# Transformer layer: rotary decay-masked attention, SiLU-gated feed-forward, Hadamard-rotated W2

A Trainium2 kernel in raw Bass, and a series of changes to it. Each change is traced through the code, then its result is given.

Four sequences are handled as two halves of 512 tokens, and the attention runs as 16 units, one per half and pair of heads, with the next half's normalisation and projections filled in between. Most fp32 operands are split into a high and a low float32r part: ScalarE writes the high copy, VectorE or GpSimd subtracts it to get the low one, and TensorE forms three products of two such operands. Weights pass through a ring of three slots in `w_raw`, loaded by DMA, and projections take PSUM banks in the fixed order of the list `LIN`, eight at first and then two by turns. Each engine has its own instruction queue; cumulative semaphore counts such as `lin_full`, `swapped`, `rope_hi`, `mask_done` and `shift_done` are all that orders one engine against another.

## The inputs

The reference program's inputs, by name, type and shape:

~~~text
L0_attn_x: float32 [4, 256, 256]
L0_attn_wq: float32 [2048, 256]
L0_attn_wk: float32 [512, 256]
L0_attn_wv: float32 [512, 256]
L0_attn_wo: float32 [256, 2048]
L0_ffn_W1: float32 [1024, 256]
L0_ffn_W2: float32 [256, 1024]
L0_ffn_W3: float32 [1024, 256]
~~~

## The kernel

This version passes the check below. Parts that the changes do not touch are left out, as marked.

~~~python
from contextlib import ExitStack
import numpy as np
import concourse.bass as bass
from concourse import mybir
F32 = mybir.dt.float32
F32R = mybir.dt.float32r
ALU = mybir.AluOpType
ACT = mybir.ActivationFunctionType
P = 128
D = 256
KD = D // P
SEQ = 256
NSEQ = 4
HALVES = 2
TOK = NSEQ * SEQ // HALVES
BH = TOK // SEQ
TT = TOK // P
HEADS = 16
KVH = 4
PAIRS = HEADS // 2
PPG = PAIRS // KVH
HID = 1024
HT = HID // P
EPS = 1e-5
UNITS = HALVES * PAIRS
CH = 1024
AT_K, AT_V, AT_Q, AT_O = 0, CH, 2 * CH, 6 * CH
W_COLS = 10 * CH
AT_W2 = AT_K
AT_FF = AT_Q
CHUNKS = [("wv", 0, AT_V), ("wq", 0, AT_Q), ("wk", 0, AT_K), ("wq", 1, AT_Q + CH), ("wo", 0, AT_O),
          ("wq", 2, AT_Q + 2 * CH), ("wo", 1, AT_O + CH), ("wq", 3, AT_Q + 3 * CH), ("wo", 2, AT_O + 2 * CH),
          ("wo", 3, AT_O + 3 * CH),
          ("w1", 0, AT_FF), ("w3", 0, AT_FF + CH), ("w1", 1, AT_FF + 2 * CH), ("w3", 1, AT_FF + 3 * CH),
          ("w2", 0, AT_W2), ("w2", 1, AT_W2 + CH)]
CHUNK_NO = {(w, i): n for n, (w, i, _) in enumerate(CHUNKS)}
SLOTS = 3
FIRST_CHUNKS = 5
FIRST = ((2, 0, D), (1, 0, D), (1, D, 2 * D))
FIRST_OF = {n: at for n, _, at in FIRST}
WARM_FIRST, WARM_NEXT = 13, 1
LOW_ON_DVE = (0, 3, 5, 7)
START = [("X", 0, k) for k in range(KD)] + [("K", 0, 0), ("Q", 0, 0), ("Q", 0, 1), ("V", 0, 0), ("V", 0, 1), ("V", 0, 2), ("V", 0, 3), ("Q", 0, 2), ("Q", 0, 3)]
def queries(u):
    c, p = divmod(u + 2, PAIRS)
    return [("Q", c, 2 * p), ("Q", c, 2 * p + 1)] if u + 2 < UNITS else []
def key(u):
    c, p = divmod(u + 2, PAIRS)
    return [("K", c, p // PPG)] if u + 2 < UNITS and p % PPG == 0 else []
def values(u):
    return [("V", 1, t) for t in range(TT)] if u == PAIRS else []
def turned(u):
    c, p = divmod(u, PAIRS)
    return [("X", c + 1, k) for k in range(KD)] if p == PAIRS - 3 else []
STATS_AT = {3: (0,), 4: (1, 2, 3), 8: (0,), 9: (1, 2), 10: (3,)}
SHIFT_AT, APPLY_AT = (5, 11), (5, 12)
def norm_part(u):
    tiles = STATS_AT.get(u, ())
    return u // PAIRS + 1, tiles, TT - 1 in tiles
def unit_chunk(u):
    if u < PAIRS:
        return FIRST_CHUNKS + u if FIRST_CHUNKS + u < CHUNK_NO[("w1", 0)] else None
    return {9: CHUNK_NO[("w1", 0)], 11: CHUNK_NO[("w3", 0)],
            12: CHUNK_NO[("w1", 1)], 13: CHUNK_NO[("w3", 1)]}.get(u)
LIN = START + [i for u in range(UNITS) for i in values(u)[:2] + queries(u) + values(u)[2:] + key(u) + turned(u)]
LIN_NO = {item: n for n, item in enumerate(LIN)}
ROPE = [i for i in LIN if i[0] in "KQ"]
ROPE_NO = {item: n for n, item in enumerate(ROPE)}
V_NO = {item: n for n, item in enumerate(i for i in LIN if i[0] == "V")}
X_NO = {item: n for n, item in enumerate(i for i in LIN if i[0] == "X")}
SUM_ON_DVE = (0, 1, 2, 3)
ROPE_LOW_ON_DVE = (0, 1, 2, 3)
S_FIRST0, S_SECOND, S_FIRST1 = range(3)
S_OF_SEQ = (S_FIRST0, S_FIRST1)
W2_TILES = 4
def build(nc, x, wk, wv, wq, wo, w1, w3, w2, cos, sin, decay, ident, hadamard, out):
    dram = {"wk": wk, "wv": wv, "wq": wq, "wo": wo, "w1": w1, "w3": w3, "w2": w2}
    with ExitStack() as ctx:
        def sb(name, shape, dt=F32):
            return ctx.enter_context(nc.sbuf_tensor(name, shape, dt))
        def sem(name):
            return ctx.enter_context(nc.semaphore(name))
        w_hi = sb("w_hi", [P, W_COLS], F32R)
        w_lo = sb("w_lo", [P, W_COLS], F32R)
        w_raw = sb("w_raw", [P, SLOTS, CH])
        x_sb = sb("x_sb", [P, HALVES * TT, D])
# ... lines 87 to 97 left out
        p_lo = sb("p_lo", [P, 3, TOK], F32R)
        o_hi = sb("o_hi", [P, BH, 2, SEQ], F32R)
        o_lo = sb("o_lo", [P, BH, 2, SEQ], F32R)
        cos_sb = sb("cos_sb", [P, SEQ])
        sin_sb = sb("sin_sb", [P, SEQ])
# ... lines 103 to 112 left out
        bank = [ctx.enter_context(nc.psum_tensor(f"bank{i}", [P, 512], F32)) for i in range(8)]
# ... lines 114 to 156 left out
        def wait_low_weights(engine, n):
            on_dve = sum(m <= n for m in LOW_ON_DVE)
            if n in LOW_ON_DVE:
                engine.wait_ge(w_lo_dve, on_dve)
            else:
                engine.wait_ge(w_lo_pool, n + 1 - on_dve)
        def wait_rope_sum(engine, r):
            on_dve = sum(m <= r for m in SUM_ON_DVE)
            if r in SUM_ON_DVE:
                engine.wait_ge(rope_sum_dve, on_dve)
            else:
                engine.wait_ge(rope_sum_pool, r + 1 - on_dve)
        def wait_rope_low(engine, r):
            on_dve = sum(m <= r for m in ROPE_LOW_ON_DVE)
            if r in ROPE_LOW_ON_DVE:
                engine.wait_ge(rope_lo_dve, on_dve)
            else:
                engine.wait_ge(rope_lo_pool, r + 1 - on_dve)
        def lin_bank(n):
            return bank[n] if n < len(bank) else bank[n % 2]
        def rope_dst(item):
            kind, _, n = item
            if kind == "K":
                return k_hi[:, n % 2, :], k_lo[:, n % 2, :]
            return q_hi[:, n // 2 % 2, n % 2, :], q_lo[:, n // 2 % 2, n % 2, :]
        def w2_part(w, m):
            return w[:, AT_W2 + m * 512:AT_W2 + (m + 1) * 512]
        def w2_tile(w, h):
            return w[:, AT_W2:AT_W2 + 2 * CH].rearrange("p (c a d) -> p c a d", c=2, a=HT)[:, :, h, :]
        @block.sync
        def _(sp):
            def load_first(i):
                n, a, b = FIRST[i]
                w, j, _ = CHUNKS[n]
                sp.dma_start(w_raw[:, n % SLOTS, a:b], dram[w][j][:, a:b]).then_inc(first_loaded[i], 16)
            def load_chunk(n):
                if n >= SLOTS:
                    wait_low_weights(sp, n - SLOTS)
                w, i, _ = CHUNKS[n]
                a = FIRST_OF.get(n, 0)
                sp.dma_start(w_raw[:, n % SLOTS, a:], dram[w][i][:, a:]).then_inc(w_loaded[n % SLOTS], 16)
            def load_x(i):
                sp.dma_start(x_sb[:, 2 * i:2 * i + 2, :], x[i]).then_inc(x_loaded[i], 16)
            def load_decay(i):
                sp.dma_start(decay_sb[:, 4 * i:4 * i + 4, :], decay[i]).then_inc(decay_loaded[i], 16)
# ... lines 202 to 228 left out
        def _(pe):
            def product(o, a_hi, a_lo, b_hi, b_lo, first, last, shared=False):
                pe.matmul(o, a_hi, b_hi, start=first, stop=False, skip_group_check=shared)
                pe.matmul(o, a_hi, b_lo, start=False, stop=False, skip_group_check=shared)
                return pe.matmul(o, a_lo, b_hi, start=False, stop=last, skip_group_check=shared)
            def lin_wait(item):
                n = LIN_NO[item]
                if n >= len(bank):
                    pe.wait_ge(lin_free, (n - 2 if n >= len(bank) + 2 else n - len(bank)) + 1)
                return lin_bank(n)
            def transpose_norm(dst, full, i, k):
                for t in range(TT):
                    if i == 3:
                        pe.wait_ge(xn_dve, 3 + t + 1)
                    else:
                        pe.wait_ge(xn_act, 1 + TT * (i - 1) + t + 1)
                    last = pe.transpose(dst[:, t * P:(t + 1) * P], xn[:, t, k * P:(k + 1) * P], ident_sb[:])
                last.then_inc(full, 1)
            def turn_first(b):
                o = lin_bank(LIN_NO[("X", 0, b)])
                for t in (2 * b, 2 * b + 1):
                    if t == 3:
                        pe.wait_ge(xn_act, 1)
                    else:
                        pe.wait_ge(xn_dve, t + 1)
                    for k in range(KD):
                        at = k * SEQ + t % 2 * P
                        last = pe.transpose(o[:, at:at + P], xn[:, t, k * P:(k + 1) * P], ident_sb[:])
                last.then_inc(lin_full, 1)
            def warm(times):
                for _ in range(times):
                    pe.matmul(bank[7][:], o_hi[:, 0, 0, 0:P], o_hi[:, 0, :, :], start=True, stop=True)
            def turn(i, k):
                transpose_norm(lin_wait(("X", i, k)), lin_full, i, k)
# ... lines 263 to 294 left out
            def project_values(c, t):
                o = lin_wait(("V", c, t))
                pe.wait_ge(lin_free, LIN_NO[("X", c, KD - 1)] + 1)
                wait_low_weights(pe, CHUNK_NO[("wv", 0)])
                for k in range(KD):
                    a, b = slice(t * P, (t + 1) * P), slice(AT_V + k * 512, AT_V + (k + 1) * 512)
                    last = product(o[:], xt_hi[:, k, a], xt_lo[:, k, a], w_hi[:, b], w_lo[:, b],
                                   k == 0, k == KD - 1)
                last.then_inc(lin_full, 1)
# ... lines 304 to 324 left out
            def attend(u, b):
                c, p = divmod(u, PAIRS)
                g = p // PPG
                pe.wait_ge(p_lo_done, 3 * u + (S_FIRST1 if b else S_SECOND) + 1)
                pe.wait_ge(lin_free, LIN_NO[("V", c, 2 * b + 1)] + 1)
                if 2 * u + b:
# ... lines 331 to 336 left out
                product(second, v_hi[:, 2 * b + 1, g, :], v_lo[:, 2 * b + 1, g, :],
                        p_hi[:, S_SECOND, a], p_lo[:, S_SECOND, a], False, True).then_inc(o_full, 1)
            def project_out(u, b):
                c, p = divmod(u, PAIRS)
                pe.wait_ge(o_lo_done, 2 * u + b + 1)
                wait_low_weights(pe, CHUNK_NO[("wo", p // 2)])
                if c and p == 0:
                    pe.wait_ge(x2_done, BH * (c - 1) + b + 1)
                for h in range(2):
                    w = slice(AT_O + (2 * p + h) * D, AT_O + (2 * p + h + 1) * D)
                    for t in range(2):
                        a = slice(t * P, (t + 1) * P)
                        last = product(y_bank[b][:, t * D:(t + 1) * D], o_hi[:, b, h, a], o_lo[:, b, h, a],
                                       w_hi[:, w], w_lo[:, w], p == 0 and h == 0 and t == 0,
                                       p == PAIRS - 1 and h == 1 and t == 1, shared=True)
                if p == PAIRS - 1:
                    last.then_inc(y_full, 1)
            def up(c, h):
# ... lines 355 to 364 left out
                for j in range(2):
                    at = AT_FF + (h // 4 * 2 + j) * CH + h % 4 * KD * P
                    for k in range(KD):
                        a = slice(at + k * P, at + (k + 1) * P)
                        last = product(up_bank[n % 2][j][:], w_hi[:, a], w_lo[:, a], xt_hi[:, k, :], xt_lo[:, k, :],
                                       k == 0, k == KD - 1)
                last.then_inc(up_full, 1)
            def transform(m):
                pe.wait_ge(w2_lo_done, m // 2 + 1)
                if m == 0:
                    pe.wait_ge(had_done, 1)
                    pe.wait_ge(p_lo_done, 3 * UNITS)
                elif m == 1:
                    pe.wait_ge(o_lo_done, 2 * UNITS)
                else:
                    pe.wait_ge(t_free, m - 1)
                pe.matmul(t_bank[m % 2][:], had[:], w2_part(w_hi, m), start=True, stop=False)
                pe.matmul(t_bank[m % 2][:], had[:], w2_part(w_lo, m), start=False, stop=True).then_inc(t_full, 1)
            def down(c, h, tiles):
                pe.wait_ge(hid_lo_done, c * HT + h + 1)
                for t in tiles:
                    if h == 0 and c:
                        pe.wait_ge(out_done, t + 1)
                    elif h == 0 and t == 0:
                        pe.wait_ge(x2_done, HALVES * BH)
                        pe.wait_ge(t_free, W2_TILES)
                    elif h == 0 and t == 2:
                        pe.wait_ge(t_free, W2_TILES + KD)
                    a = slice(t * P, (t + 1) * P)
                    last = product(down_bank[t][:, 0:D], hid_hi[:, h, a], hid_lo[:, h, a],
                                   w2_tile(w_hi, h), w2_tile(w_lo, h), h == 0, h == HT - 1)
                    if h == HT - 1:
                        last.then_inc(down_full, 1)
            def fill(items):
                for item in items:
                    if item[0] == "X":
                        turn(*item[1:])
                    elif item[0] == "V":
                        project_values(*item[1:])
                    else:
                        project(item)
# ... lines 406 to 414 left out
            project_part(("Q", 0, 0), 1)
            fill(START[4:10])
            for u in range(UNITS + 1):
                if u < UNITS:
                    scores(u, S_FIRST0)
                    scores(u, S_SECOND)
                if u == 0:
                    fill(START[10:])
                if u == UNITS:
                    up(0, 2)
# ... lines 425 to 428 left out
                if u < UNITS:
                    fill(values(u)[:1])
                    scores(u, S_FIRST1)
                    fill(values(u)[1:2] + queries(u))
                if u:
                    project_out(u - 1, 0)
                if u in (UNITS - 2, UNITS - 1):
                    up(0, u - UNITS + 2)
                if u < UNITS:
                    fill(values(u)[2:3])
                    attend(u, 0)
                    fill(values(u)[3:] + key(u) + turned(u))
            up(0, 3)
            project_out(UNITS - 1, 1)
# ... lines 443 to 447 left out
            for k in range(KD):
                pe.wait_ge(t_free, W2_TILES - KD + k + 1)
                transpose_norm(t_bank[k], t_full, 3, k)
            for tiles in ((0, 1), (2, 3)):
                for h in range(HT):
                    down(0, h, tiles)
            for h in range(HT + 3):
                if h < HT:
# ... lines 456 to 459 left out
        def _(act):
            def high_first(i):
                n, a, b = FIRST[i]
                at = CHUNKS[n][2]
                act.wait_ge(first_loaded[i], 16)
                act.activation(w_hi[:, at + a:at + b], w_raw[:, n % SLOTS, a:b], ACT.Copy).then_inc(first_hi, 1)
            def high_weights(n):
                _, _, at = CHUNKS[n]
                a = FIRST_OF.get(n, 0)
                act.wait_ge(w_loaded[n % SLOTS], 16 * (n // SLOTS + 1))
                if n >= CHUNK_NO[("w1", 0)]:
                    i = (at - AT_Q) // CH
                    act.wait_ge(lin_full, LIN_NO[("Q", 1, 4 * i + 3)] + 1)
                act.activation(w_hi[:, at + a:at + CH], w_raw[:, n % SLOTS, a:], ACT.Copy).then_inc(w_hi_done, 1)
            def high_x(i, k):
                n = LIN_NO[("X", i, k)]
                act.wait_ge(lin_full, n + 1)
                act.activation(xt_hi[:, k, :], lin_bank(n)[:], ACT.Copy).then_inc(x_hi_done, 1)
            def high_x_first(b):
                n = LIN_NO[("X", 0, b)]
                act.wait_ge(lin_full, n + 1)
                act.activation(xt_hi[:, :, b * SEQ:(b + 1) * SEQ], lin_bank(n)[:].rearrange("p (k t) -> p k t", k=KD),
                               ACT.Copy).then_inc(x_hi_done, 1)
            def norm_apply(i, tiles):
                half = i % HALVES
                act.wait_ge(shift_done, i + 1)
                if i:
                    act.wait_ge(lin_full, LIN_NO[("X", i - 1, KD - 1)] + 1)
                for t in tiles:
                    act.activation(xn[:, t, :], x_sb[:, half * TT + t, :], ACT.Identity, bias=shift[:, t:t + 1],
                                   scale=rstd[:, t:t + 1]).then_inc(xn_act, 1)
            def high_v(c, t):
                n = LIN_NO[("V", c, t)]
                act.wait_ge(lin_full, n + 1)
                act.activation(v_hi[:, t, :, :].rearrange("p g e -> p (g e)"), lin_bank(n)[:],
                               ACT.Copy).then_inc(v_hi_done, 1)
            def swap(item):
                n, r = LIN_NO[item], ROPE_NO[item]
                act.wait_ge(lin_full, n + 1)
                if r >= 2:
                    wait_rope_sum(act, r - 2)
                h = P // 2
                act.activation(rope_b[0:h, r % 2, :], lin_bank(n)[h:P], ACT.Copy)
                act.activation(rope_b[h:P, r % 2, :], lin_bank(n)[0:h], ACT.Copy).then_inc(swapped, 1)
            def high_rope(item):
                r = ROPE_NO[item]
                wait_rope_sum(act, r)
                act.activation(rope_dst(item)[0], qk[:, r % 2, :], ACT.Copy).then_inc(rope_hi, 1)
            def high_p(u, s):
                n = 3 * u + s
                act.wait_ge(mask_done, n + 1)
                if u:
                    act.wait_ge(o_full, 2 * u - (s == S_FIRST0))
                act.activation(p_hi[:, s, :], s_bank[s][:], ACT.Copy).then_inc(p_hi_done, 1)
            def high_o(u, b):
                act.wait_ge(o_full, 2 * u + b + 1)
                act.activation(o_hi[:, b, :, :].rearrange("p h t -> p (h t)"), o_bank[:],
                               ACT.Copy).then_inc(o_hi_done, 1)
            def silu(n):
                act.wait_ge(up_full, n + 1)
                if n >= 2:
                    act.wait_ge(hid_done, n - 1)
                act.activation(rope_a[:, n % 2, :], up_bank[n % 2][0][:], ACT.Silu).then_inc(silu_done, 1)
            def high_hid(n):
                act.wait_ge(hid_done, n + 1)
                if n < 4:
                    act.wait_ge(o_full, 2 * UNITS - 1 + n // 2)
                act.activation(hid_hi[:, n % HT, :], rope_b[:, n % 2, :], ACT.Copy).then_inc(hid_hi_done, 1)
            def high_w2(dc):
                _, _, at = CHUNKS[CHUNK_NO[("w2", dc)]]
                act.wait_ge(fly_done, 3 * (dc + 1))
                act.activation(w_hi[:, at:at + CH], xn_flat, ACT.Copy).then_inc(w2_hi_done, 1)
            def high_t(m):
                act.wait_ge(t_full, m + 1)
                dst = w2_part(w_hi, m) if m < W2_TILES else xt_hi[:, m - W2_TILES, :]
                act.activation(dst, t_bank[m % 2][:], ACT.Copy).then_inc(t_hi_done, 1)
            def fill(*lists):
                for items in lists:
                    for item in items:
                        if item[0] == "X":
                            high_x(*item[1:])
                        elif item[0] == "V":
                            high_v(*item[1:])
                        else:
                            swap(item)
            act.dma_start(ident_sb[:], ident).then_inc(ident_loaded, 16)
            act.dma_start(x_sb[:, 2:4, :], x[1]).then_inc(x_loaded[1], 16)
            high_first(0)
            high_first(1)
            high_x_first(0)
            norm_apply(0, (3,))
            high_first(2)
            high_x_first(1)
            high_weights(0)
            high_weights(1)
            swap(("K", 0, 0))
            swap(("Q", 0, 0))
            high_rope(("K", 0, 0))
            swap(("Q", 0, 1))
            high_rope(("Q", 0, 0))
            high_v(0, 0)
            high_rope(("Q", 0, 1))
            high_weights(2)
            high_v(0, 1)
            high_v(0, 2)
            high_v(0, 3)
            swap(("Q", 0, 2))
            high_weights(3)
            high_p(0, S_FIRST0)
            high_p(0, S_SECOND)
            swap(("Q", 0, 3))
            high_rope(("Q", 0, 2))
            high_rope(("Q", 0, 3))
            high_weights(4)
            for u in range(UNITS):
                if u:
                    before = queries(u - 1)
                    fill(key(u - 1) + turned(u - 1))
                    for item in before[:1]:
                        high_rope(item)
                    high_p(u, S_FIRST0)
                    for item in before[1:]:
                        high_rope(item)
                    high_o(u - 1, 1)
                    high_p(u, S_SECOND)
                if u in APPLY_AT:
                    norm_apply(u // PAIRS + 1, range(2))
                fill(values(u)[:2] + queries(u)[:1])
                for item in key(u - 1) if u else []:
                    high_rope(item)
                fill(queries(u)[1:])
                high_p(u, S_FIRST1)
                if u in (UNITS - 2, UNITS - 1):
                    silu(u - UNITS + 2)
                fill(values(u)[2:3])
                high_o(u, 0)
                fill(values(u)[3:])
                if unit_chunk(u) is not None:
                    high_weights(unit_chunk(u))
                if u in APPLY_AT:
                    norm_apply(u // PAIRS + 1, range(2, TT))
            high_hid(0)
            high_hid(1)
            high_w2(0)
            silu(2)
            high_o(UNITS - 1, 1)
            high_hid(2)
            act.wait_ge(had_loaded, 16)
            act.activation(had[:], had_raw[:], ACT.Copy).then_inc(had_done, 1)
            silu(3)
            high_hid(3)
            high_w2(1)
            for n in range(4, HALVES * HT):
                silu(n)
                if n == 6:
                    high_t(2)
                    high_t(3)
                high_hid(n)
                if n == 4:
                    high_t(0)
                    high_t(1)
                if n == 7:
                    high_t(4)
                    high_t(5)
            for n in (5, 7):
                act.wait_ge(out_done, n + 1)
                act.dma_start(out[n], x_sb[:, n, :]).then_inc(stored, 16)
        @block.gpsimd
        def _(pool):
            def inverse_deviation(n, t):
                pool.wait_ge(eps_done, n + 1)
                pool.tensor_tensor(rstd[:, t], var_eps[:, t], minus_half[:, t], ALU.pow).then_inc(rstd_done, 1)
            def rope_add(item):
                r = ROPE_NO[item]
                pool.wait_ge(rope_parts, r + 1)
                if r >= 2:
                    wait_rope_low(pool, r - 2)
                pool.tensor_tensor(qk[:, r % 2, :], rope_a[:, r % 2, :], rope_b[:, r % 2, :],
                                   ALU.add).then_inc(rope_sum_pool, 1)
            def low_rope(item):
                r = ROPE_NO[item]
                hi, lo = rope_dst(item)
                pool.wait_ge(rope_hi, r + 1)
                pool.tensor_tensor(lo, qk[:, r % 2, :], hi.bitcast(F32), ALU.subtract).then_inc(rope_lo_pool, 1)
            def low_weights(n):
                _, _, at = CHUNKS[n]
                a = FIRST_OF.get(n, 0)
                pool.wait_ge(w_hi_done, n + 1)
                pool.tensor_tensor(w_lo[:, at + a:at + CH], w_raw[:, n % SLOTS, a:],
                                   w_hi[:, at + a:at + CH].bitcast(F32), ALU.subtract).then_inc(w_lo_pool, 1)
# ... lines 650 to 653 left out
                else:
                    pool.wait_ge(w_loaded[n % SLOTS], 16 * (n // SLOTS + 1))
                    if dc:
                        pool.wait_ge(w2_lo_done, dc)
                    else:
                        pool.wait_ge(lin_full, LIN_NO[("X", 2, KD - 1)] + 1)
                src, dst = w_raw[:, n % SLOTS, :], xn_flat
                if step == 1:
                    src, dst = dst, src
                s, d = (a.rearrange("p (m two r) -> p m two r", m=1 << step, two=2) for a in (src, dst))
                pool.tensor_tensor(d[:, :, 0, :], s[:, :, 0, :], s[:, :, 1, :], ALU.add)
                pool.tensor_tensor(d[:, :, 1, :], s[:, :, 0, :], s[:, :, 1, :], ALU.subtract).then_inc(fly_done, 1)
            pool.memset(minus_half[:], -0.5).then_inc(half_set, 1)
            pool.memset(o_hi[:, 0, :, :].bitcast(F32), 0.0).then_inc(zeroed, 1)
            pool.wait_ge(half_set, 1)
            inverse_deviation(0, slice(0, 2))
            inverse_deviation(1, slice(2, TT))
            low_weights(1)
            low_weights(2)
            rope_add(("Q", 0, 3))
            low_rope(("Q", 0, 3))
            low_weights(4)
            for u in range(UNITS):
                if u:
                    before = queries(u - 1)
                    for item in before[:1]:
                        low_rope(item)
                    if u in SHIFT_AT:
                        inverse_deviation(u // PAIRS + 2, slice(0, TT))
                    for item in key(u - 1):
                        rope_add(item)
                    for item in before[1:] + key(u - 1):
                        low_rope(item)
                for item in queries(u):
                    rope_add(item)
                if unit_chunk(u) is not None and unit_chunk(u) not in LOW_ON_DVE:
                    low_weights(unit_chunk(u))
                if u >= UNITS - 2:
                    for step in range(3):
                        butterfly(u - UNITS + 2, step)
            inverse_deviation(4, slice(0, TT))
        @block.vector
        def _(dve):
            def tile_stats(i, t):
                half = i % HALVES
                if i >= HALVES:
                    dve.wait_ge(x2_done, BH * half + t // 2 + 1)
                else:
                    dve.wait_ge(x_loaded[BH * half + t // 2], 16)
                if i:
                    dve.wait_ge(mv_done, TT * i)
                dve.bn_stats(stats[:, t, :], x_sb[:, half * TT + t, :]).then_inc(stats_done, 1)
            def tile_mean(i, t):
                dve.wait_ge(stats_done, TT * i + t + 1)
                dve.bn_aggr(mean_var[:, t, :], stats[:, t, :]).then_inc(mv_done, 1)
            def add_eps(i, t):
                dve.wait_ge(mv_done, TT * i + t.stop)
                dve.tensor_scalar(var_eps[:, t], mean_var[:, t, 1], EPS, None, ALU.add).then_inc(eps_done, 1)
            def norm_variance(i):
                for t in range(TT):
                    tile_mean(i, t)
                add_eps(i, slice(0, TT))
            def norm_shift(i, t):
                dve.wait_ge(rstd_done, i + 2)
                if i:
                    dve.wait_ge(xn_act, 1 + TT * (i - 1))
                dve.scalar_tensor_tensor(shift[:, t], mean_var[:, t, 0], -1.0, rstd[:, t], ALU.mult,
                                         ALU.mult).then_inc(shift_done, 1)
            def norm_apply(i, tiles):
                half = i % HALVES
                dve.wait_ge(rstd_done, i + 2 if i or tiles[0] >= 2 else 1)
                if i:
                    dve.wait_ge(lin_full, LIN_NO[("X", i - 1, KD - 1)] + 1)
                if i == 3:
                    dve.wait_ge(w2_lo_done, 2)
                for t in tiles:
                    dve.tensor_scalar(xn[:, t, :], x_sb[:, half * TT + t, :], mean_var[:, t, 0:1], rstd[:, t:t + 1],
                                      ALU.subtract, ALU.mult).then_inc(xn_dve, 1)
            def low_first(i):
                n, a, b = FIRST[i]
                at = CHUNKS[n][2]
                dve.wait_ge(first_hi, i + 1)
                dve.tensor_tensor(w_lo[:, at + a:at + b], w_raw[:, n % SLOTS, a:b],
                                  w_hi[:, at + a:at + b].bitcast(F32), ALU.subtract).then_inc(first_lo, 1)
            def low_weights(n):
                _, _, at = CHUNKS[n]
                dve.wait_ge(w_hi_done, n + 1)
                dve.tensor_tensor(w_lo[:, at:at + CH], w_raw[:, n % SLOTS, :], w_hi[:, at:at + CH].bitcast(F32),
                                  ALU.subtract).then_inc(w_lo_dve, 1)
            def low_x(i, k):
                n = LIN_NO[("X", i, k)]
                dve.wait_ge(x_hi_done, X_NO[("X", i, k)] + 1)
                dve.tensor_tensor(xt_lo[:, k, :], lin_bank(n)[:], xt_hi[:, k, :].bitcast(F32),
                                  ALU.subtract).then_inc(lin_free, 1)
            def low_x_first(b):
                n = LIN_NO[("X", 0, b)]
                i = slice(b * SEQ, (b + 1) * SEQ)
                dve.wait_ge(x_hi_done, b + 1)
                dve.tensor_tensor(xt_lo[:, :, i], lin_bank(n)[:].rearrange("p (k t) -> p k t", k=KD),
                                  xt_hi[:, :, i].bitcast(F32), ALU.subtract).then_inc(lin_free, 1)
            def low_v(c, t):
                n = LIN_NO[("V", c, t)]
                dve.wait_ge(v_hi_done, V_NO[("V", c, t)] + 1)
                dve.tensor_tensor(v_lo[:, t, :, :].rearrange("p g e -> p (g e)"), lin_bank(n)[:],
                                  v_hi[:, t, :, :].rearrange("p g e -> p (g e)").bitcast(F32),
                                  ALU.subtract).then_inc(lin_free, 1)
            def rotate(item):
                n, r = LIN_NO[item], ROPE_NO[item]
                dve.wait_ge(swapped, r + 1)
                if r >= 2:
                    wait_rope_sum(dve, r - 2)
                src, a, b = (m.rearrange("p (b t) -> p b t", b=BH)
                             for m in (lin_bank(n)[:], rope_a[:, r % 2, :], rope_b[:, r % 2, :]))
                c, s = (tb[:].unsqueeze(1).broadcast_to([P, BH, SEQ]) for tb in (cos_sb, sin_sb))
                dve.tensor_tensor(a, src, c, ALU.mult).then_inc(lin_free, 1)
                dve.tensor_tensor(b, b, s, ALU.mult).then_inc(rope_parts, 1)
            def rope_add(item):
                r = ROPE_NO[item]
                dve.wait_ge(rope_parts, r + 1)
                if r >= 2:
                    wait_rope_low(dve, r - 2)
                dve.tensor_tensor(qk[:, r % 2, :], rope_a[:, r % 2, :], rope_b[:, r % 2, :],
                                  ALU.add).then_inc(rope_sum_dve, 1)
            def low_rope(item):
                r = ROPE_NO[item]
                hi, lo = rope_dst(item)
                dve.wait_ge(rope_hi, r + 1)
                dve.tensor_tensor(lo, qk[:, r % 2, :], hi.bitcast(F32), ALU.subtract).then_inc(rope_lo_dve, 1)
            def mask(u, s):
                c, p = divmod(u, PAIRS)
                n = 3 * u + s
                dve.wait_ge(s_full, n + 1)
                if c == 0 and p % 2 == 0:
                    dve.wait_ge(decay_loaded[p // 2], 16)
                table = decay_sb[:, 2 * p:2 * p + 2, :]
                src = s_bank[s][:].rearrange("p (h t) -> p h t", h=2)
                if s == S_SECOND:
                    table = table[:, :, 0:P].unsqueeze(1).broadcast_to([P, BH, 2, P])
                    src = s_bank[s][:].rearrange("p (b h t) -> p b h t", b=BH, h=2)
                dve.tensor_tensor(src, src, table, ALU.mult).then_inc(mask_done, 1)
            def low_p(u, s):
                n = 3 * u + s
                dve.wait_ge(p_hi_done, n + 1)
                dve.tensor_tensor(p_lo[:, s, :], s_bank[s][:], p_hi[:, s, :].bitcast(F32),
                                  ALU.subtract).then_inc(p_lo_done, 1)
            def low_o(u, b):
                dve.wait_ge(o_hi_done, 2 * u + b + 1)
                dve.tensor_tensor(o_lo[:, b, :, :].rearrange("p h t -> p (h t)"), o_bank[:],
                                  o_hi[:, b, :, :].rearrange("p h t -> p (h t)").bitcast(F32),
                                  ALU.subtract).then_inc(o_lo_done, 1)
            def add_attention(c, b):
                dve.wait_ge(y_full, BH * c + b + 1)
                tiles = x_sb[:, c * TT + 2 * b:c * TT + 2 * b + 2, :]
                dve.tensor_tensor(tiles, y_bank[b][:].rearrange("p (t d) -> p t d", t=2), tiles,
                                  ALU.add).then_inc(x2_done, 1)
            def hidden(n):
                dve.wait_ge(silu_done, n + 1)
                if n >= 2:
                    dve.wait_ge(hid_lo_done, n - 1)
                dve.tensor_tensor(rope_b[:, n % 2, :], up_bank[n % 2][1][:], rope_a[:, n % 2, :],
                                  ALU.mult).then_inc(hid_done, 1)
            def low_hid(n):
                dve.wait_ge(hid_hi_done, n + 1)
                dve.tensor_tensor(hid_lo[:, n % HT, :], rope_b[:, n % 2, :], hid_hi[:, n % HT, :].bitcast(F32),
                                  ALU.subtract).then_inc(hid_lo_done, 1)
            def low_w2(dc):
                _, _, at = CHUNKS[CHUNK_NO[("w2", dc)]]
                dve.wait_ge(w2_hi_done, dc + 1)
                dve.tensor_tensor(w_lo[:, at:at + CH], xn_flat, w_hi[:, at:at + CH].bitcast(F32),
                                  ALU.subtract).then_inc(w2_lo_done, 1)
            def low_t(m):
                dve.wait_ge(t_hi_done, m + 1)
                if m < W2_TILES:
                    dst, hi = w2_part(w_lo, m), w2_part(w_hi, m)
                else:
                    dst, hi = xt_lo[:, m - W2_TILES, :], xt_hi[:, m - W2_TILES, :]
                dve.tensor_tensor(dst, t_bank[m % 2][:], hi.bitcast(F32), ALU.subtract).then_inc(t_free, 1)
            def finish(n):
                dve.wait_ge(down_full, n + 1)
                dve.tensor_tensor(x_sb[:, n, :], down_bank[n % TT][:, 0:D], x_sb[:, n, :],
                                  ALU.add).then_inc(out_done, 1)
            def fill(*lists):
                for items in lists:
                    for item in items:
                        if item[0] == "X":
                            low_x(*item[1:])
                        elif item[0] == "V":
                            low_v(*item[1:])
                        else:
                            rotate(item)
            for b in range(BH):
                for t in (2 * b, 2 * b + 1):
                    tile_stats(0, t)
                for t in (2 * b, 2 * b + 1):
                    tile_mean(0, t)
                add_eps(0, slice(2 * b, 2 * b + 2))
            low_first(0)
            norm_apply(0, (0,))
            norm_apply(0, (1,))
            low_first(1)
            norm_shift(0, slice(3, TT))
            norm_apply(0, (2,))
            low_x_first(0)
            low_first(2)
            low_x_first(1)
            low_weights(0)
            dve.wait_ge(tables_loaded, 32)
            rotate(("K", 0, 0))
            rope_add(("K", 0, 0))
            rotate(("Q", 0, 0))
            low_rope(("K", 0, 0))
            rope_add(("Q", 0, 0))
            rotate(("Q", 0, 1))
            low_rope(("Q", 0, 0))
            rope_add(("Q", 0, 1))
            low_rope(("Q", 0, 1))
            fill(START[5:9])
            mask(0, S_FIRST0)
            mask(0, S_SECOND)
            low_p(0, S_FIRST0)
            low_weights(3)
            rotate(("Q", 0, 2))
            rope_add(("Q", 0, 2))
            rotate(("Q", 0, 3))
            low_rope(("Q", 0, 2))
            low_p(0, S_SECOND)
            for u in range(UNITS):
                if u in SHIFT_AT:
                    norm_shift(u // PAIRS + 1, slice(0, TT))
                if u:
                    mask(u, S_FIRST0)
                    mask(u, S_SECOND)
                    fill(key(u - 1) + turned(u - 1))
                    low_p(u, S_FIRST0)
                    low_o(u - 1, 1)
                    low_p(u, S_SECOND)
                fill(values(u)[:1])
                mask(u, S_FIRST1)
                if u == PAIRS + 1:
                    add_attention(0, 1)
                fill(values(u)[1:2] + queries(u))
                if u in (UNITS - 2, UNITS - 1):
                    hidden(u - UNITS + 2)
                fill(values(u)[2:3])
                low_o(u, 0)
                low_p(u, S_FIRST1)
                if u == PAIRS:
                    add_attention(0, 0)
                fill(values(u)[3:])
                if unit_chunk(u) in LOW_ON_DVE:
                    low_weights(unit_chunk(u))
                i, tiles, whole = norm_part(u)
                for t in tiles:
                    tile_stats(i, t)
                if whole:
                    norm_variance(i)
            low_hid(0)
            low_hid(1)
            low_w2(0)
            hidden(2)
            low_o(UNITS - 1, 1)
            add_attention(1, 0)
            low_hid(2)
            hidden(3)
            low_hid(3)
            add_attention(1, 1)
            for t in range(TT):
                tile_stats(3, t)
            norm_variance(3)
            hidden(4)
            low_w2(1)
            low_hid(4)
            low_t(0)
            low_t(1)
            hidden(5)
            low_hid(5)
            norm_apply(3, range(TT))
            hidden(6)
            low_t(2)
            low_t(3)
            low_hid(6)
            hidden(7)
            low_hid(7)
            low_t(4)
# ... lines 938 to 945 left out
def tables():
# ... lines 947 to 955 left out
    signs = np.array([[-1.0 if bin(i & j).count("1") % 2 else 1.0 for j in range(P)] for i in range(P)])
    return {"cos": cos, "sin": sin, "decay": decay, "ident": np.eye(P, dtype=f),
            "hadamard": (signs / np.sqrt(HID)).astype(f)}
def layouts(x, wq, wk, wv, wo, w1, w2, w3):
    def stationary(w):
        r = w.reshape(-1, 4, P, KD, P).transpose(0, 4, 1, 3, 2)
        return r.reshape(-1, P, 4 * KD * P)
    return {
        "x": x.reshape(NSEQ, 2, P, D).transpose(0, 2, 1, 3),
        "wk": stationary(wk),
# ... lines 966 to 972 left out
def kernel(L0_attn_x, L0_attn_wq, L0_attn_wk, L0_attn_wv, L0_attn_wo, L0_ffn_W1, L0_ffn_W2, L0_ffn_W3):
# ... lines 974 to 980 left out
    for name, a in laid.items():
        a = np.ascontiguousarray(a)
        arrays[f"in_{name}"] = a
        args[name] = nc.dram_tensor(f"in_{name}", a.shape, mybir.dt.from_np(a.dtype), kind="ExternalInput").ap()
    out = nc.dram_tensor("out", (HALVES * TT, P, D), F32, kind="ExternalOutput").ap()
    build(nc, out=out, **args)
    r = run_bass_kernel_spmd(nc, [arrays], core_ids=[0])
    return r.results[0]["out"].reshape(NSEQ, SEQ, D)
~~~

## The check

Each version is built for the chip and then run in the instruction-level simulator with its race detector on. The run must end, and the outputs must be finite and agree with the reference within bounds. A version can fail by a data race (a PSUM bank conflict among them), a semaphore race, a deadlock, NaN or inf, wrong values, a read of memory that it has not written, or a refusal by the build. The simulator fills memory that was never written with NaN and refuses most reads of bytes that still belong to an earlier tile.

## Change 1, to the kernel above

~~~diff
--- before.py
+++ after.py
@@ -907,6 +907,8 @@
                     tile_stats(i, t)
                 if whole:
                     norm_variance(i)
+                if u in SHIFT_AT:
+                    norm_shift(i, slice(0, TT))
             low_hid(0)
             low_hid(1)
             low_w2(0)
~~~

VectorE gets a further `norm_shift(i, slice(0, TT))` at the end of units 5 and 11, and the call at the start of those units stays. Two things are to be checked: whether each write of `shift` is ordered against ScalarE's reads of it in `norm_apply`, and whether the counts of `shift_done` that `norm_apply` waits for still stand for the write that it needs.

On ScalarE, unit 5 reads columns 0 and 1 of `shift` in `norm_apply(u // PAIRS + 1, range(2))`, then issues `high_o(u, 0)`, and last reads columns 2 and 3 in `norm_apply(u // PAIRS + 1, range(2, TT))`. These reads raise `xn_act` from 1 to 5. The added call has `i` = 1, so `dve.wait_ge(xn_act, 1 + TT * (i - 1))` asks for 1, left by the first half. The furthest ScalarE instruction that VectorE has waited for is `high_o(5, 0)`, through `o_hi_done` 11 in `low_o`. Columns 2 and 3 are read behind it, so the new write is unordered against them.

`shift_done` now reaches 3 in unit 5, so `norm_apply(2, range(2))` no longer waits for unit 11's write by that count. `high_p(12, S_FIRST0)` ahead of it needs `mask_done` 37, which VectorE's queue, strict FIFO by the Trainium skill's PSUM page, gives after that write.

`mean_var` and `rstd` are unchanged between the two calls in unit 5, so the second call would store the same values; the check still counts the unordered write as a data race.

Verdict: it fails with a data race.

Result: the version failed with a data race.

~~~text
RaceCondition: Single-core race (core 0)
WRITE(shift) without proper synchronization with prior op READ(shift) which is Activation instruction #113, but this WRITE is only synchronized with Activation instructions through #111.
Prior Instruction I-2415 : ACT Activation out=[dt.float32@xn_set+768:[[1024, 128], [1, 256]]] in=[dt.float32@x_sb_set+1792:[[2048, 128], [1, 256]], dt.float32@shift_set+3:[[4, 128], [1, 1]], dt.float32@rstd_set+3:[[4, 128], [1, 1]], 0] func=ActivationFunctionType.Identity  update:S[xn_act]++1
[cut]
~~~

## Change 2, to the kernel above

This one passes the check and is taken as given; a later change starts from it.

~~~diff
--- before.py
+++ after.py
@@ -52,11 +52,6 @@
 def turned(u):
     c, p = divmod(u, PAIRS)
     return [("X", c + 1, k) for k in range(KD)] if p == PAIRS - 3 else []
-STATS_AT = {3: (0,), 4: (1, 2, 3), 8: (0,), 9: (1, 2), 10: (3,)}
-SHIFT_AT, APPLY_AT = (5, 11), (5, 12)
-def norm_part(u):
-    tiles = STATS_AT.get(u, ())
-    return u // PAIRS + 1, tiles, TT - 1 in tiles
 def unit_chunk(u):
     if u < PAIRS:
         return FIRST_CHUNKS + u if FIRST_CHUNKS + u < CHUNK_NO[("w1", 0)] else None
@@ -582,8 +577,6 @@
                         high_rope(item)
                     high_o(u - 1, 1)
                     high_p(u, S_SECOND)
-                if u in APPLY_AT:
-                    norm_apply(u // PAIRS + 1, range(2))
                 fill(values(u)[:2] + queries(u)[:1])
                 for item in key(u - 1) if u else []:
                     high_rope(item)
@@ -596,8 +589,8 @@
                 fill(values(u)[3:])
                 if unit_chunk(u) is not None:
                     high_weights(unit_chunk(u))
-                if u in APPLY_AT:
-                    norm_apply(u // PAIRS + 1, range(2, TT))
+                if u % PAIRS == 4:
+                    norm_apply(u // PAIRS + 1, range(TT))
             high_hid(0)
             high_hid(1)
             high_w2(0)
@@ -678,7 +671,7 @@
                     before = queries(u - 1)
                     for item in before[:1]:
                         low_rope(item)
-                    if u in SHIFT_AT:
+                    if u % PAIRS == 3:
                         inverse_deviation(u // PAIRS + 2, slice(0, TT))
                     for item in key(u - 1):
                         rope_add(item)
@@ -878,8 +871,6 @@
             low_rope(("Q", 0, 2))
             low_p(0, S_SECOND)
             for u in range(UNITS):
-                if u in SHIFT_AT:
-                    norm_shift(u // PAIRS + 1, slice(0, TT))
                 if u:
                     mask(u, S_FIRST0)
                     mask(u, S_SECOND)
@@ -902,11 +893,13 @@
                 fill(values(u)[3:])
                 if unit_chunk(u) in LOW_ON_DVE:
                     low_weights(unit_chunk(u))
-                i, tiles, whole = norm_part(u)
-                for t in tiles:
+                i, p = u // PAIRS + 1, u % PAIRS
+                for t in ((0,), (1, 2), (3,))[p] if p < 3 else ():
                     tile_stats(i, t)
-                if whole:
+                if p == 2:
                     norm_variance(i)
+                if p == 3:
+                    norm_shift(i, slice(0, TT))
             low_hid(0)
             low_hid(1)
             low_w2(0)
~~~

## Change 3, to the kernel above

~~~diff
--- before.py
+++ after.py
@@ -582,8 +582,6 @@
                         high_rope(item)
                     high_o(u - 1, 1)
                     high_p(u, S_SECOND)
-                if u in APPLY_AT:
-                    norm_apply(u // PAIRS + 1, range(2))
                 fill(values(u)[:2] + queries(u)[:1])
                 for item in key(u - 1) if u else []:
                     high_rope(item)
@@ -596,8 +594,8 @@
                 fill(values(u)[3:])
                 if unit_chunk(u) is not None:
                     high_weights(unit_chunk(u))
-                if u in APPLY_AT:
-                    norm_apply(u // PAIRS + 1, range(2, TT))
+                if u % PAIRS == 4:
+                    norm_apply(u // PAIRS + 1, range(TT))
             high_hid(0)
             high_hid(1)
             high_w2(0)
~~~

ScalarE's two-part `norm_apply` in units 5 and 12 becomes one call over all tiles at the end of units 4 and 12. Two things are to be checked: whether `shift_done` can reach 2 without any `rope_hi` increment that ScalarE issues after unit 4, and whether `xn` is complete for the `turn` calls in unit 13.

ScalarE now ends unit 4 with `norm_apply(1, range(TT))`, which waits for `shift_done` 2; the opening gave 1. The second increment is VectorE's `norm_shift` at the start of unit 5, which waits for `rstd_done` 3. GpSimd's opening gave 2, and the third comes from `inverse_deviation` in its unit 5, behind `low_rope` of `before[:1]`. There `before` is `queries(4)`, whose first item ("Q", 0, 12) is number 15 in `ROPE`, so `pool.wait_ge(rope_hi, r + 1)` asks for 16. Through unit 4 ScalarE issues 15 `high_rope` calls, the last for ("Q", 0, 11); the sixteenth comes early in its unit 5, behind the `norm_apply`.

So ScalarE waits for VectorE with 1 of 2, VectorE for GpSimd with 2 of 3, and GpSimd for ScalarE with 15 of 16. The circle is closed.

For unit 13, `norm_apply(2, range(TT))` at the end of unit 12 would add `xn_act` 6 to 9, the counts that `transpose_norm` awaits for `i` = 2, after `shift_done` 3 from the start of unit 11. That place is in order, but the engines deadlock eight units earlier.

Verdict: it deadlocks.

Result: the version deadlocked.

~~~text
DeadlockException: Deadlock detected!
simulate(): machine quiescent with 7 timeline(s) still parked — deadlock:
  Core 0: ACT waits for DVE, DVE waits for PL, PL waits for ACT.
  Core 0: ACT is stuck at I-2378 (EventSemaphore, just before kernel.py:489): shift_done (Sem132) is 1 and must be >= 2. DVE I-3295 (TensorScalarPtr, kernel.py:718) would add 1, but comes 1 instruction after I-3294, where DVE is stuck; 1 more instruction would add to it.
  Core 0: DVE is stuck at I-3294 (EventSemaphore, just before kernel.py:718): rstd_done (Sem129) is 2 and must be >= 3. PL I-2893 (TensorTensor, kernel.py:629) would add 1, but comes 1 instruction after I-2891, where PL is stuck; 2 more instructions would add to it.
[cut]
~~~

## Change 4, on top of change 2

~~~diff
--- before.py
+++ after.py
@@ -857,15 +857,16 @@
             low_rope(("K", 0, 0))
             rope_add(("Q", 0, 0))
             rotate(("Q", 0, 1))
+            low_v(0, 0)
+            rope_add(("Q", 0, 1))
             low_rope(("Q", 0, 0))
-            rope_add(("Q", 0, 1))
+            low_v(0, 1)
             low_rope(("Q", 0, 1))
-            fill(START[5:9])
+            low_v(0, 2)
+            low_v(0, 3)
             mask(0, S_FIRST0)
-            mask(0, S_SECOND)
-            low_p(0, S_FIRST0)
+            rotate(("Q", 0, 2))
             low_weights(3)
-            rotate(("Q", 0, 2))
             rope_add(("Q", 0, 2))
             rotate(("Q", 0, 3))
             low_rope(("Q", 0, 2))
~~~

VectorE's opening now interleaves `low_v` with the rope steps, moves `rotate(("Q", 0, 2))` ahead of `low_weights(3)`, and omits `mask(0, S_SECOND)` and `low_p(0, S_FIRST0)`. Two things are to be checked: whether `low_v(0, 0)` gets `v_hi_done` without the `rope_add(("Q", 0, 1))` behind it, and whether `mask_done` and `p_lo_done` reach the counts that `high_p` and `attend` await.

`low_v(0, 0)` waits for `v_hi_done` 1. ScalarE issues `high_v(0, 0)` after `high_rope(("Q", 0, 0))`, which needs `rope_sum_dve` 2 from `rope_add(("Q", 0, 0))`, ahead on VectorE. The call that needs `rope_add(("Q", 0, 1))` is `high_rope(("Q", 0, 1))`, and it comes after `high_v(0, 0)`. This place holds.

VectorE's opening now holds one `mask`, so `mask_done` is 1; the next is `mask(0, S_FIRST1)` in the unit loop. ScalarE issues `high_p(0, S_FIRST0)`, which needs 1, then `high_p(0, S_SECOND)`, which needs 2, then `swap(("Q", 0, 3))`. VectorE, before its loop, issues `rotate(("Q", 0, 3))`; the item is number 4 in `ROPE`, so it waits for `swapped` 5, and only four swaps precede `high_p`.

ScalarE thus holds 1 of 2 and waits for a mask behind `rotate`; VectorE holds 4 of 5 and waits for the swap behind `high_p`. Neither can move. The omitted `low_p(0, S_FIRST0)` is a second fault: `attend(0, 0)` asks for `p_lo_done` 2, and one increment stands ahead of `low_o(0, 0)`. That lies behind `rotate`, so the first circle is met first, a deadlock.

Verdict: it deadlocks.

Result: the version deadlocked.

~~~text
DeadlockException: Deadlock detected!
simulate(): machine quiescent with 6 timeline(s) still parked — deadlock:
  Core 0: DVE waits for ACT, ACT waits for DVE.
  Core 0: DVE is stuck at I-3130 (EventSemaphore, just before kernel.py:761): swapped (Sem137) is 4 and must be >= 5. ACT I-2236 (Activation, kernel.py:498) would add 1, but comes 3 instructions after I-2232, where ACT is stuck; 35 more instructions would add to it.
  Core 0: ACT is stuck at I-2232 (Activation, kernel.py:508): mask_done (Sem145) is 1 and must be >= 2. DVE I-3139 (TensorTensor, kernel.py:786) would add 1, but comes 6 instructions after I-3130, where DVE is stuck; 45 more instructions would add to it.
[cut]
~~~
